# A change to a kernel

A Trainium2 kernel in Tile. Each change is traced through the code before it is run; then its result is given, and at the end why.

## The inputs

From the reference program:

~~~python
kernel_name = 'mk_gps_d2_gnn_r8_627e7e'
~~~

The reference program's inputs, by name, type and shape:

~~~text
x: float32 [1250, 512]
src: int32 [40000]
dst: int32 [40000]
edge_attr_64: float32 [40000, 64]
L0_gnn_W_l: float32 [512, 512]
L0_gnn_b_l: float32 [512]
L0_gnn_W_r: float32 [512, 512]
L0_gnn_gamma: float32 [512]
L0_gnn_beta: float32 [512]
L0_mix_W_qk: float32 [1024, 512]
L0_ffn_attn_norm_w: float32 [512]
L0_ffn_wq: float32 [512, 512]
L0_ffn_wk: float32 [512, 512]
L0_ffn_wv: float32 [512, 512]
L0_ffn_wo: float32 [512, 512]
L0_ffn_ffn_norm_w: float32 [512]
L0_ffn_router_w: float32 [512, 8]
L0_ffn_w1: float32 [8, 512, 2048]
L0_ffn_w2: float32 [8, 2048, 512]
L1_gnn_u: float32 [1, 16]
L1_gnn_W1: float32 [576, 1024]
L1_gnn_b1: float32 [1024]
L1_gnn_W2: float32 [1024, 512]
L1_gnn_b2: float32 [512]
L1_mix_w_qkv: float32 [512, 1536]
L1_mix_proj_mat: float32 [8, 64, 64]
L1_mix_w_proj: float32 [512, 512]
L1_mix_b_proj: float32 [512]
L1_ffn_router_w: float32 [512, 8]
L1_ffn_w1: float32 [8, 512, 256]
L1_ffn_b1: float32 [8, 256]
L1_ffn_w2: float32 [8, 256, 512]
L1_ffn_b2: float32 [8, 512]
~~~

## The kernel

This version passes the check below. Parts that the changes do not touch are left out, as marked.

~~~python
import contextlib
import numpy as np
import concourse.bass as bass
import concourse.tile as tile
from concourse import mybir
F32 = mybir.dt.float32
F32R = mybir.dt.float32r
F16 = mybir.dt.float16
BF16 = mybir.dt.bfloat16
I32 = mybir.dt.int32
U32 = mybir.dt.uint32
AF = mybir.ActivationFunctionType
OP = mybir.AluOpType
AX = mybir.AxisListType
PSUM = bass.MemoryType.PSUM
DRAM = bass.MemoryType.DRAM
IND = bass.IndirectOffsetOnAxis
P = 125
NT = 10
N = P * NT
D = 512
KB = D // 128
CH = ((0, 500), (500, 500), (1000, 250))
NE = 40000
EG = 80
EJ = 4
EW = 38
EH = 8
# ... lines 29 to 34 stand in the diff
    def __init__(self, tc, I, out, caps0, caps1, upto=99, dump=None):
        self.tc, self.nc, self.I, self.out = tc, tc.nc, I, out
        self.caps0, self.caps1 = caps0, caps1
        self.upto, self.dump = upto, dump or {}
        self.n = 0
    def pool(self, name, bufs=1, side=None, space=None):
        kw = {} if space is None else {"space": space}
        if side is not None:
            kw["side"] = side
        if space is not DRAM:
            kw["reuse_waits"] = "tile"
        return self.tc.tile_pool(name=name, bufs=bufs, **kw)
    def nm(self, s):
        self.n += 1
        return f"{s}_{self.n}"
    def split(self, hi, lo, src, hi_eng="act", lo_eng="dve"):
        nc = self.nc
        if hi_eng == "act":
            nc.scalar.activation(hi, src, AF.Copy)
        elif hi_eng == "dve":
            nc.vector.tensor_copy(hi, src)
        else:
            nc.gpsimd.tensor_copy(hi, src)
        e = nc.vector if lo_eng == "dve" else nc.gpsimd
        e.tensor_tensor(lo, src, hi.bitcast(F32), op=OP.subtract)
    def rsqrt(self, pool, v, scale, eps, w, tag=""):
        nc, p = self.nc, v.shape[0]
        t = lambda s, d=F32: pool.tile([128, w], d, tag="rs" + tag + s, name=self.nm("rs" + s))[:p]
        a, m, r, x, y = t("a"), t("m", I32), t("r", I32), t("x"), t("y")
        nc.vector.tensor_scalar(a, v, scale, eps, op0=OP.mult, op1=OP.add)
        nc.vector.tensor_scalar(m, a.bitcast(I32), 1, None, op0=OP.logical_shift_right)
        nc.vector.tensor_scalar(r, m, -1, 0x5F3759DF, op0=OP.mult, op1=OP.add)
        cur = r.bitcast(F32)
        for k in range(3):
            nxt = t(f"n{k}")
            nc.vector.tensor_tensor(x, cur, cur, op=OP.mult)
            nc.vector.scalar_tensor_tensor(y, x, -0.5, a, op0=OP.mult, op1=OP.mult)
            nc.vector.scalar_tensor_tensor(nxt, y, 1.5, cur, op0=OP.add, op1=OP.mult)
            cur = nxt
        return cur
    def load_w(self, raw_pool, pool, src, m, tag, dma=None, lo_eng="dve", hi_eng="act", kb=KB, raw_tag="wraw"):
        nc = self.nc
        hi = pool.tile([128, kb, m], F32R, tag=tag + "h", name=self.nm(tag + "h"))
        lo = pool.tile([128, kb, m], F32R, tag=tag + "l", name=self.nm(tag + "l"))
        for k in range(kb):
            raw = raw_pool.tile([128, m], F32, tag=raw_tag, name=self.nm(raw_tag))
            (dma or nc.sync).dma_start(raw, src[:, k, :])
            self.split(hi[:, k, :], lo[:, k, :], raw, lo_eng=lo_eng, hi_eng=hi_eng)
        return hi, lo
    def mm3(self, out, terms, start=True, stop=True):
        nc = self.nc
        seq = []
        for (ah, al), (bh, bl) in terms:
            seq += [(ah, bh), (ah, bl), (al, bh)]
        for i, (a, b) in enumerate(seq):
            nc.tensor.matmul(out, a, b, start=start and i == 0, stop=stop and i == len(seq) - 1)
# ... lines 91 to 93 left out
    def emit(self):
        nc, tc = self.nc, self.tc
        with contextlib.ExitStack() as es:
            self.const = es.enter_context(self.pool("const"))
            self.dram = es.enter_context(self.pool("dram", space=DRAM))
            c = self.const
            self.ident = c.tile([128, 128], F32, name="ident")
            nc.sync.dma_start(self.ident, self.I["ident"])
            C = self.C = {}
# ... lines 103 to 106 left out
            self.rdeg = self.dram.tile([1, N], F32, name="rdeg")
            self.B = self.dram.tile([EH * N, D + 4], F32, name="B")
            self.layer0()
    def layer0(self):
# ... lines 111 to 116 stand in the diff
                right = contextlib.ExitStack()
                pN = right.enter_context(self.pool("l0n", side="right"))
                self.xN = (pN.tile([P, NT, D], F32R, name="xNh"), pN.tile([P, NT, D], F32R, name="xNl"))
                pA = right.enter_context(self.pool("l0a", side="right"))
                self.A = pA.tile([P, N * NT], F16, name="A")
                self.front(pA)
                pM = e2.enter_context(self.pool("l0m"))
# ... lines 124 to 140 stand in the diff
            if "x2" in self.dump:
                nc.sync.dma_start(self.dump["x2"], self.acc)
            self.refill(self.B, max(self.caps1))
            self.edge_general()
            self.layer1()
    def edges(self, pA, one, wk, ps):
        nc, tc, I, ident = self.nc, self.tc, self.I, self.ident
# ... lines 148 to 150 left out
        tmp = ep.enter_context(self.pool("fre", side="right"))
        t = lambda s, w=P * EJ: tmp.tile([EG, w], F32, name="e" + s)
        sf, df, sh, sl, dr, ky, st = t("sf"), t("df"), t("sh"), t("sl"), t("dr"), t("ky"), t("st", 4)
# ... lines 154 to 159 left out
        nc.vector.tensor_reduce(st[:, 0:1], df, AX.X, OP.min)
        nc.vector.tensor_reduce(st[:, 1:2], df, AX.X, OP.max)
        nc.vector.tensor_scalar(st[:, 0:1], st[:, 0:1], float(N - EW), None, op0=OP.min)
        nc.vector.tensor_tensor(st[:, 2:3], st[:, 1:2], st[:, 0:1], op=OP.subtract)
        nc.vector.tensor_scalar(st[:, 3:4], st[:, 0:1], float(NT), None, op0=OP.mult)
        nc.vector.tensor_scalar(dr, df, st[:, 0:1], None, op0=OP.subtract)
        nc.vector.tensor_scalar(sh, sf, 1.0 / P, -62.0 / P, op0=OP.mult, op1=OP.add)
        nc.vector.tensor_scalar(sh, sh, MAGIC, None, op0=OP.add)
        nc.vector.tensor_scalar(sh, sh, MAGIC, None, op0=OP.subtract)
        nc.vector.scalar_tensor_tensor(sl, sh, -float(P), sf, op0=OP.mult, op1=OP.add)
        nc.vector.scalar_tensor_tensor(ky, dr, float(NT), sh, op0=OP.mult, op1=OP.add)
# ... lines 171 to 173 left out
        self.drd = self.dram.tile([P, EJ * EG], F32, name="drd")
# ... lines 175 to 177 left out
        for v, dst in ((ky, kyT), (sl, slT), (dr, drT)):
            pt = ps.tile([P, EJ, EG], F32, tag="mm", name=self.nm("pe"))
# ... lines 180 to 191 left out
        def group(g, psh):
# ... lines 193 to 200 left out
            with tc.issue_after(adds[-3].ins) if len(adds) > 2 else contextlib.nullcontext():
                at = nc.vector.value_load(base10[:, g:g + 1], min_val=0, max_val=(N - EW) * NT)
# ... lines 203 to 205 left out
    def front(self, pA):
        nc, tc, I = self.nc, self.tc, self.I
        A, ident, xT, xN = self.A, self.ident, self.xT, self.xN
        es = contextlib.ExitStack()
        one = es.enter_context(self.pool("fr1", bufs=1))
        wk = es.enter_context(self.pool("frw", bufs=2))
# ... lines 212 to 218 left out
        ph = contextlib.ExitStack()
        ph1 = [ph.enter_context(self.pool("frk", bufs=2)), ph.enter_context(self.pool("frk1"))]
        mv = one.tile([P, NT, 2], F32, name="mv")
        x = {}
        def norm(h):
            for i in range(5 * h, 5 * h + 5):
                x[i] = wk.tile([P, D], F32, tag="x", bufs=5, name=self.nm("x"))
                nc.sync.dma_start(x[i], I["x"][i * P:(i + 1) * P, :])
                s6 = wk.tile([P, 6], F32, tag="s6", name=self.nm("s6"))
                nc.vector.bn_stats(s6, x[i])
                nc.vector.bn_aggr(mv[:, i, :], s6)
            r = self.rsqrt(wk, mv[:, 5 * h:5 * h + 5, 1], 1.0, 1e-5, 5)
            for k in range(5):
                i = 5 * h + k
                xn = ph1[0].tile([P, D], F32, tag="xn", bufs=3, name=self.nm("xn"))
                nc.vector.tensor_scalar(xn, x[i], mv[:, i, 0:1], r[:, k:k + 1], op0=OP.subtract, op1=OP.mult)
                self.split(xN[0][:, i, :], xN[1][:, i, :], xn)
                pt = psm.tile([128, KB, P], F32, tag="mm", name=self.nm("tp"))
                for kb in range(KB):
                    nc.tensor.transpose(pt[:, kb, :], xn[:, kb * 128:(kb + 1) * 128], ident[:P, :P])
                s = slice(i * P, (i + 1) * P)
                self.split(xT[0][:, :, s], xT[1][:, :, s], pt)
# ... lines 241 to 247 left out
        W = {}
# ... lines 249 to 251 left out
        def mixk(i):
# ... lines 253 to 258 left out
            kh = ph1[0].tile([P, D], F32R, tag="kh", name=self.nm("kh"))
            kl = ph1[0].tile([P, D], F32R, tag="kl", name=self.nm("kl"))
# ... lines 261 to 268 left out
        def kvout():
            ps1 = psm.tile([128, KB, 2], F32, tag="mm", name="ksum")
# ... lines 271 to 313 left out
        def turn():
            ph.close()
            ph1[:] = [None, es.enter_context(self.pool("frq1"))]
            weights("q")
# ... lines 318 to 329 left out
    def neighbours(self, pA, mT):
        nc, tc, I = self.nc, self.tc, self.I
        A, xN = self.A, self.xN
        Av = A.rearrange("p (d s) -> p s d", s=NT)
        with contextlib.ExitStack() as es:
# ... lines 335 to 337 left out
            ps = es.enter_context(self.pool("psa", bufs=4, space=PSUM))
# ... lines 339 to 372 left out
    def general(self, mT, flag):
        nc, tc = self.nc, self.tc
        rv = nc.values_load(flag, min_val=0, max_val=1)
        BK, NB = 250, 8
        with contextlib.ExitStack() as es:
# ... lines 378 to 380 left out
            ps = es.enter_context(self.pool("psge", space=PSUM))
# ... lines 382 to 392 left out
            W = BK * NB // NT
            acc = one.tile([P, W, NT], F32, name="gacc")
            rd = one.tile([128, W], F32, name="grd")
            for o in list(range(0, N - W, W)) + [N - W]:
# ... lines 397 to 420 left out
                nc.scalar.dma_start(self.rdeg[:, o:o + W], rd[0:1, :])
                for m in range(KB):
                    w = slice(m * 128, (m + 1) * 128)
                    pt = ps.tile([128, W], F32, tag="m", name="gpm")
                    for k in range(2):
                        for s in range(NT):
                            nc.tensor.matmul(pt, self.xN[k].bitcast(F32)[:, s, w], acc[:, :, s],
                                             start=k == 0 and s == 0, stop=k == 1 and s == NT - 1)
                    a32 = wk.tile([128, W], F32, name="ga32")
                    nc.vector.tensor_tensor(a32, pt, rd, op=OP.mult)
                    self.split(mT[0][:, m, o:o + W], mT[1][:, m, o:o + W], a32)
    def gnn0(self, mT, hT):
        nc, tc, I, xT, ident = self.nc, self.tc, self.I, self.xT, self.ident
        with contextlib.ExitStack() as es:
            one = es.enter_context(self.pool("g01"))
            wk = es.enter_context(self.pool("g0w", bufs=2))
            ps = es.enter_context(self.pool("psg", bufs=4, space=PSUM))
            vec = one.tile([128, 3, KB], F32, name="gvec")
            nc.sync.dma_start(vec, I["gnn0v"])
            Wl = self.load_w(wk, one, I["wl"], D, "wl")
            Wr = self.load_w(wk, one, I["wr"], D, "wr")
            for m in range(KB):
                w = slice(m * 128, (m + 1) * 128)
                st = wk.tile([128, 3, 6], F32, tag="bst", name=self.nm("bst"))
                for c, (o, n) in enumerate(CH):
                    pt = ps.tile([128, 500], F32, tag="g", name=self.nm("g"))[:, :n]
                    self.mm3(pt, [((Y[0][:, kb, w], Y[1][:, kb, w]), (X[0][:, kb, o:o + n], X[1][:, kb, o:o + n]))
                                  for Y, X in ((Wr, xT), (Wl, mT)) for kb in range(KB)])
                    h = hT[:, m, o:o + n]
                    nc.scalar.activation(h, pt, AF.Relu, bias=vec[:, 0, m:m + 1])
                    nc.vector.bn_stats(st[:, c, :], h)
                mv = wk.tile([128, 2], F32, tag="bmv", name=self.nm("bmv"))
                nc.vector.bn_aggr(mv, st)
                r = self.rsqrt(wk, mv[:, 1:2], 1.0, 1e-5, 1)
                g = wk.tile([128, 2], F32, tag="bg", name=self.nm("bg"))
                nc.vector.tensor_tensor(g[:, 0:1], r, vec[:, 1, m:m + 1], op=OP.mult)
                nc.vector.tensor_tensor(g[:, 1:2], mv[:, 0:1], g[:, 0:1], op=OP.mult)
                nc.vector.tensor_tensor(g[:, 1:2], vec[:, 2, m:m + 1], g[:, 1:2], op=OP.subtract)
# ... lines 459 to 471 stand in the diff
            for o in range(0, NT, 2):
                ids = range(o, min(o + 2, NT))
# ... lines 474 to 480 stand in the diff
                        nc.tensor.transpose(pt[:, m * 128:(m + 1) * 128], hT[:, m, rows], ident)
                    nc.vector.tensor_tensor(r, pt, r, op=OP.add)
                    nc.sync.dma_start(acc[rows, :], r)
                    if "x1" in self.dump:
                        nc.sync.dma_start(self.dump["x1"][rows, :], r)
                    s6 = wk.tile([P, 6], F32, tag="s6", name=self.nm("s6"))
                    nc.vector.bn_stats(s6, r)
                    nc.vector.bn_aggr(mv[:, i, :], s6)
                    xs[i] = r
                rs = self.rsqrt(wk, mv[:, o:o + k, 1], 1.0, 1e-5, k)
                v = wk.tile([P, 2, 2], F32, tag="v", name=self.nm("v"))
                nc.vector.tensor_tensor(v[:, 0, :k], rs, rs, op=OP.mult)
                nc.vector.tensor_tensor(v[:, 0, :k], v[:, 0, :k], mv[:, o:o + k, 1], op=OP.mult)
# ... lines 494 to 502 stand in the diff
                        nc.tensor.transpose(pt[:, (i - o) * P:(i - o + 1) * P], ts[i][:, kb * 128:(kb + 1) * 128], ident[:P, :P])
                    h, l = (U[q][kb // 2][:, kb % 2, o * P:(o + k) * P] for q in range(2))
# ... lines 505 to 541 stand in the diff
                nc.vector.tensor_tensor(b[:, :, :X], pt[:, :4, X:], bc(cs[:, 1, i, :X], X), op=OP.mult)
                nc.vector.tensor_tensor(b[:, :, X:], pt[:, :4, :X], bc(cs[:, 1, i, X:], X), op=OP.mult)
                v = d["v"]
                for h in range(2):
# ... lines 546 to 562 stand in the diff
                mx = wk.tile([P, 10], F32, tag="mx", bufs=6, name=self.nm("mx"))
                for c, o in enumerate(range(0, n, CW)):
# ... lines 565 to 574 stand in the diff
                if k > 1:
                    nc.vector.tensor_reduce(mx[:, 3:4], mx[:, :k], AX.X, OP.max)
# ... lines 577 to 583 stand in the diff
                    nc.vector.tensor_reduce(mx[:, 8:9], mx[:, 5:5 + k], AX.X, OP.add)
                nc.vector.reciprocal(mx[:, 9:10], mx[:, 8:9] if k > 1 else mx[:, 5:6])
                return p, mx[:, 9:10]
# ... lines 587 to 598 stand in the diff
                            if full or not (a == 1 and b == 0):
                                u = (j + a) % 4 * P
                                nc.tensor.transpose(tp[:, a, b, :], ps[b][(j + a) // 4][:, u:u + P], ident[:P, :P])
                    if full:
                        self.split(ph, pl, tp)
                    else:
                        nc.gpsimd.memset(ph.bitcast(F32)[:, 1, 0, :], 0.0)
                        nc.gpsimd.memset(pl.bitcast(F32)[:, 1, 0, :], 0.0)
                        self.split(ph[:, 0], pl[:, 0], tp[:, 0])
                        self.split(ph[:, 1, 1], pl[:, 1, 1], tp[:, 1, 1])
                    for a in range(2):
                        for k, x in enumerate((ph, pl)):
                            nc.tensor.matmul(o, v[:, j + a, h, :], x[:, a].rearrange("p b c -> p (b c)"),
                                             start=j == 0 and a == 0 and k == 0, stop=j == last and a == 1 and k == 1)
                nc.scalar.activation(acc[main, :], o[other, :], AF.Copy)
                nc.vector.tensor_tensor(acc[main, :], o[main, :], acc[main, :], op=OP.add)
            def finish(hp, q, acc, rs):
# ... lines 616 to 645 stand in the diff
            nxt = first(0)
# ... lines 647 to 687 stand in the diff
        with self.pool("fill") as p:
            z = p.tile([116, D + 4], F32, name="z")
            nc.gpsimd.memset(z[:, :D], 0.0)
            nc.gpsimd.memset(z[:, D:], FAR)
            for e in range(EH):
                r = -(-most // 116)
                dst = self.B[e * N:e * N + 116 * r, :].rearrange("(p r) d -> p r d", r=r)
                nc.scalar.dma_start(dst, z.unsqueeze(1).to_broadcast([116, r, D + 4]))
    def refill(self, rows, most):
        nc = self.nc
        with self.pool("fill2") as p:
            z = p.tile([116, 4], F32, name="z2")
            nc.gpsimd.memset(z, FAR)
            for e in range(EH):
                r = -(-most // 116)
                dst = self.B[e * N:e * N + 116 * r, D:].rearrange("(p r) d -> p r d", r=r)
                nc.scalar.dma_start(dst, z.unsqueeze(1).to_broadcast([116, r, 4]))
    def moe(self, rt, caps, w1, w2, nf, fb, gelu, dst, bias=None, side=None):
        nc, tc, ident = self.nc, self.tc, self.ident
        CM = max(caps)
        _, ers = nc.values_load_multi_w_load_instructions(rt.erI, engines=[mybir.EngineType.SP], min_val=0, max_val=EH - 1)
        with contextlib.ExitStack() as es:
            wk = es.enter_context(self.pool("mow", bufs=2))
            psY = es.enter_context(self.pool("psY", space=PSUM))
            psH = es.enter_context(self.pool("psH", bufs=2, space=PSUM))
            psT = es.enter_context(self.pool("psX", bufs=2, space=PSUM))
            def piece(src, er, f, shape, name):
                raw = wk.tile([128, fb * D], F32, tag="raw", bufs=3, name=self.nm("raw"))
                nc.sync.dma_start(raw, src[bass.ds(er * nf + f, 1)].rearrange("o p x -> (o p) x"))
                p = [wk.tile([128, fb * D], F32R, tag="w" + h, bufs=3, name=self.nm(name + h)) for h in "hl"]
                self.split(p[0], p[1], raw)
                return [q.rearrange("p (a b) -> p a b", a=shape) for q in p]
            E = {}
            fillers = side(wk, psT) if side else []
            def take(r):
                er, cap = ers[r], caps[r]
                d = E[r] = dict(ts=[(o, min(128, cap - o)) for o in range(0, cap, 128)], gates=[], mine=[])
                X = d["X"] = [wk.tile([128, KB, CM], F32R, tag="x" + h, name=self.nm("x" + h)) for h in "hl"]
                for o, n in d["ts"]:
                    xr = wk.tile([128, D + 4], F32, tag="xr", bufs=4, name=self.nm("xr"))
                    nc.sync.dma_start(xr[:n], self.B[bass.ds(er * N + o, n), :])
                    tp = psT.tile([128, KB, 128], F32, tag="t", name=self.nm("xt"))
# ... lines 730 to 744 left out
            def hidden(r, f):
                d, cap, X = E[r], caps[r], E[r]["X"]
                A = piece(w1, ers[r], f, KB, "w1")
                d["w2"] = d.get("w2", {})
                d["w2"][f] = piece(w2, ers[r], f, fb, "w2")
                hT = [wk.tile([128, fb, CM], F32R, tag="h" + h, name=self.nm("h" + h)) for h in "hl"]
# ... lines 751 to 779 left out
            def give(r):
                d = E.pop(r)
                for (o, n), (gt, tk) in zip(d["ts"], d["gates"]):
                    tp = psT.tile([128, D], F32, tag="t", name=self.nm("yt"))
# ... lines 784 to 811 left out
    def overflow(self, rt, caps, w1, w2, nf, fb, gelu, dst, bias):
        nc, tc, C, ident = self.nc, self.tc, self.C, self.ident
        rv = nc.values_load(rt.flag, min_val=0, max_val=1)
        K = -(-(N - min(caps)) // P)
        with contextlib.ExitStack() as es:
# ... lines 817 to 819 left out
            ps = es.enter_context(self.pool("psov", bufs=2, space=PSUM))
# ... lines 821 to 827 left out
            want, at, on = (one.tile(W3, F32, name="ov" + s) for s in ("w", "a", "o"))
# ... lines 829 to 838 left out
            load = lambda t, w, engines, top: nc.values_load(flat(t)[:, bass.ds(w, 1)], engines=engines, min_val=0, max_val=top)
            with tc.For_i(0, EH * K, K) as ek:
# ... lines 841 to 846 left out
                with tc.For_i(0, K, 1) as k:
                    with tc.If(load(onI, ek + k, mybir.ALL_ENGINES, 1) > 0):
# ... lines 849 to 865 left out
                        uT = one.tile([128, KB, P], F32, name="ovu")
                        tp = ps.tile([128, KB, P], F32, tag="t", name="ovt")
# ... lines 868 to 872 left out
                        for f in range(nf):
# ... lines 874 to 877 left out
                            for q in range(fb):
                                ph = ps.tile([128, P], F32, tag="h", name="ovhp")
# ... lines 880 to 901 left out
    def edge_sums(self, wk, ps):
        nc, tc, I = self.nc, self.tc, self.I
# ... lines 904 to 912 left out
        def group(g):
            k = g % 2
            if k == 0:
                raw = wk.tile([P, 2 * EJ, 64], F32, tag="er", bufs=2, name=self.nm("er"))
# ... lines 917 to 924 left out
            with tc.issue_after(adds[-3].ins) if len(adds) > 2 else contextlib.nullcontext():
                at = nc.vector.value_load(self.baseI[:, g:g + 1], min_val=0, max_val=N - EW)
# ... lines 927 to 930 left out
        nc, tc, I, sT = self.nc, self.tc, self.I, self.sT
# ... lines 932 to 967 left out
    def layer1(self):
        nc, tc, I, ident, acc = self.nc, self.tc, self.I, self.ident, self.acc
        with contextlib.ExitStack() as es:
# ... lines 971 to 980 left out
            raw = lambda: wk.tile([128, D], F32, tag="raw", name=n_("raw"))
# ... lines 982 to 1013 left out
            S = [big.tile([128, N], F32R, name="S" + s) for s in "hl"]
            for o, n in CH:
                rd = wk.tile([128, 500], F32, tag="xs", bufs=4, name=n_("rd"))[:, :n]
# ... lines 1017 to 1031 left out
                    xs[i] = wk.tile([P, D], F32, tag="xs", bufs=4, name=n_("xs"))
# ... lines 1033 to 1104 left out
                    r = wk.tile([P, D], F32, tag="xs", bufs=4, name=n_("xs"))
# ... lines 1106 to 1110 left out
            rt = self.rt1 = Router(self, 1, I["rw1"])
            for c, (o, n) in enumerate(CH):
# ... lines 1113 to 1121 left out
                for b in range(o // P, (o + n) // P, 2):
# ... lines 1123 to 1144 left out
                        x3 = xs[i] = wk.tile([P, D], F32, tag="xs", bufs=4, name=n_("xs"))
# ... lines 1146 to 1153 left out
                    rs = self.rsqrt(wk, mv2[:, :, 1], 1.0, 1e-5, 2)
                    for i in (b, b + 1):
# ... lines 1156 to 1159 left out
                        uT = [so[:, k] for k in range(2)]
                        rt.tile(i, row, uT, wk, pst, psm, "m")
            rt.ranks(self.caps1, wk, psm, "m")
        self.moe(rt, self.caps1, I["moe1w1"], I["moe1w2"], 1, 2, AF.Gelu_apprx_tanh, self.out, bias=I["moe1b"])
class Router:
    def __init__(self, g, k, rw):
        nc, c, name = g.nc, g.const, f"r{k}"
        self.g, self.k = g, k
        t = lambda s, shape, d=F32: c.tile(shape, d, tag="rt" + s, name=name + s)
        self.w = [t("w" + s, [128, KB, EH], F32R) for s in "hl"]
        raw = t("raw", [128, KB, EH])
        nc.sync.dma_start(raw, rw)
        g.split(self.w[0], self.w[1], raw)
        self.acc = [t(f"acc{k}", [P, EH], BF16) for k in range(2)]
# ... lines 1174 to 1180 left out
    def tile(self, i, row, uT, wk, psT, ps1, pg="o"):
        g, nc, C = self.g, self.g.nc, self.g.C
        tp = psT.tile([128, KB, P], F32, tag="t", name=g.nm("rtp"))
        for kb in range(KB):
            nc.tensor.transpose(tp[:, kb, :], row[:, kb * 128:(kb + 1) * 128], g.ident[:P, :P])
        g.split(uT[0], uT[1], tp)
        pl = ps1.tile([P, EH], F32, tag=pg, name=g.nm("lg"))
        g.mm3(pl, [((uT[0][:, kb, :], uT[1][:, kb, :]), (self.w[0][:, kb, :], self.w[1][:, kb, :])) for kb in range(KB)])
        t = lambda s, shape, d=F32: wk.tile(shape, d, tag="r" + s, bufs=2, name=g.nm("r" + s))
        lg, m8, i8 = t("lg", [P, EH]), t("m8", [P, EH]), t("i8", [P, EH], U32)
        nc.vector.tensor_copy(lg, pl)
        nc.vector.max(m8, lg)
        nc.vector.max_index(i8, m8, lg)
        ix, gt, at, ri = t("ix", [P, 2]), t("gt", [P, 2]), t("at", [P, 2]), t("ri", [P, 2], I32)
        nc.vector.tensor_copy(ix, i8[:, :2])
        oh = t("oh", [P, 2, EH])
        nc.vector.tensor_tensor(oh, C["iota"][:P, :EH].unsqueeze(1).to_broadcast([P, 2, EH]),
                                ix.unsqueeze(2).to_broadcast([P, 2, EH]), op=OP.is_equal)
        sel = t("sel", [P, EH], BF16)
        nc.vector.tensor_tensor(sel, oh[:, 0, :], oh[:, 1, :], op=OP.add)
        pp = ps1.tile([P, EH], F32, tag=pg, name=g.nm("pp"))
        old, new = self.acc[i % 2], self.acc[(i + 1) % 2]
        nc.tensor.matmul(pp, C["tri"], sel, start=True, stop=False)
        nc.tensor.matmul(pp, C["one"][:, :P], old, start=False, stop=True)
        nc.vector.tensor_tensor(new, old, sel, op=OP.add)
        nc.vector.tensor_tensor(oh, oh, pp.unsqueeze(1).to_broadcast([P, 2, EH]), op=OP.mult)
        nc.vector.tensor_reduce(at, oh, AX.X, OP.add)
        nc.vector.scalar_tensor_tensor(ri, ix, float(N), at, op0=OP.mult, op1=OP.add)
        e2 = t("e2", [P, 2])
        nc.vector.tensor_tensor(e2[:, 0:1], m8[:, 1:2], m8[:, 0:1], op=OP.subtract)
        nc.scalar.activation(e2[:, 0:1], e2[:, 0:1], AF.Exp)
        nc.vector.tensor_scalar(e2[:, 1:2], e2[:, 0:1], 1.0, None, op0=OP.add)
        nc.vector.reciprocal(gt[:, 0:1], e2[:, 1:2])
        nc.vector.tensor_tensor(gt[:, 1:2], e2[:, 0:1], gt[:, 0:1], op=OP.mult)
        nc.gpsimd.tensor_copy(row[:, D:D + 1], C["tok"][:, i:i + 1])
        nc.gpsimd.tensor_copy(row[:, D + 1:D + 3], gt)
        nc.gpsimd.tensor_copy(row[:, D + 3:D + 4], ix[:, 0:1])
        for k in range(2):
            s = nc.gpsimd.indirect_dma_start(out=g.B[:, :], out_offset=IND(ap=ri[:, k:k + 1], axis=0), in_=row,
                                             in_offset=None)
            for q in self.scat:
                g.tc.declare_no_dep(s.ins, q.ins, reason="each row goes to a place of its own")
            self.scat.append(s)
    def ranks(self, caps, wk, ps1, pg="o"):
        g, nc, C = self.g, self.g.nc, self.g.C
        t = lambda s, shape: wk.tile(shape, F32, tag="k" + s, bufs=1, name=g.nm("k" + s))
        pc = ps1.tile([128, EH], F32, tag=pg, name=g.nm("pc"))
        nc.tensor.matmul(pc, C["one"], self.acc[NT % 2], start=True, stop=True)
        key, cm, cr = t("key", [128, EH]), t("cm", [128, EH, EH]), t("cr", [128, EH])
        iota = C["iota"][:, :EH]
        B3 = [128, EH, EH]
        b1 = lambda a: a.unsqueeze(1).to_broadcast(B3)
        b2 = lambda a: a.unsqueeze(2).to_broadcast(B3)
        nc.vector.tensor_copy(self.cnt, pc)
        nc.vector.scalar_tensor_tensor(key, self.cnt, float(EH), iota, op0=OP.mult, op1=OP.subtract)
        nc.vector.tensor_tensor(cm, b1(key), b2(key), op=OP.is_gt)
        nc.vector.tensor_reduce(self.rank, cm, AX.X, OP.add)
        r1 = t("r1", B3)
        nc.vector.tensor_tensor(r1, b1(self.rank), b2(iota), op=OP.is_equal)
        nc.vector.tensor_tensor(cm, r1, b1(iota), op=OP.mult)
        nc.vector.tensor_reduce(self.er, cm, AX.X, OP.add)
        nc.vector.tensor_copy(self.erI, self.er[0:1, :])
        nc.vector.tensor_tensor(cm, r1, b1(self.cnt), op=OP.mult)
        nc.vector.tensor_reduce(cr, cm, AX.X, OP.add)
        nc.vector.tensor_tensor(cr, cr, C["caps"][:, self.k, :], op=OP.is_gt)
        nc.vector.tensor_reduce(key[:, 0:1], cr, AX.X, OP.max)
        nc.vector.tensor_copy(self.flag, key[0:1, 0:1])
def emit(tc, I, out, caps0, caps1, **kw):
    Gps(tc, I, out, caps0, caps1, **kw).emit()
def layout(inputs):
    f = {k: np.asarray(v) for k, v in inputs.items()}
    rows = lambda w: np.ascontiguousarray(w.reshape(-1, 128, w.shape[-1]).transpose(1, 0, 2))
# ... lines 1253 to 1256 left out
    a["ident"] = np.eye(128, dtype=np.float32)
    a["iota16"] = np.tile(np.concatenate([np.arange(P), np.arange(EW * NT)]).astype(np.float16), (P, 1))
    a["wqk"] = rows(f["L0_mix_W_qk"].T)
    a["wl"] = rows(f["L0_gnn_W_l"].T)
    a["wr"] = rows(f["L0_gnn_W_r"].T)
    cols = lambda v: v.reshape(-1, 128).T
    a["gnn0v"] = np.ascontiguousarray(np.stack([cols(f["L0_gnn_" + k]) for k in ("b_l", "gamma", "beta")], 1))
    a["normw"] = cols(f["L0_ffn_attn_norm_w"])
    half = lambda w: w.reshape(D, 8, 32, 2).transpose(0, 1, 3, 2).reshape(D, 4, 128)
    qkv = np.concatenate([half(f["L0_ffn_wq"]), half(f["L0_ffn_wk"]), f["L0_ffn_wv"].reshape(D, 4, 128)], 2)
    a["wqkv"] = qkv.reshape(KB, 128, 4, 384).transpose(1, 2, 0, 3)
    a["wo"] = rows(f["L0_ffn_wo"])
    a["rope"] = rope()
    a["ffnw"] = f["L0_ffn_ffn_norm_w"].reshape(1, D)
    a["rw0"] = rows(f["L0_ffn_router_w"])
    a.update(constants())
    a["ea"] = f["edge_attr_64"].reshape(EG // 4, 4 * EJ, P, 64).transpose(0, 2, 1, 3).reshape(EG // 4, P, -1)
    qkv = f["L1_mix_w_qkv"]
    a["l1q"], a["l1k"], a["l1v"] = rows(qkv[:, :D].T), rows(qkv[:, D:2 * D].T), rows(qkv[:, 2 * D:])
    a["proj"] = f["L1_mix_proj_mat"].reshape(KB, 2, 64, 64).transpose(1, 2, 0, 3)
    a["wp"], a["b2"], a["bp"] = rows(f["L1_mix_w_proj"]), f["L1_gnn_b2"].reshape(1, D), f["L1_mix_b_proj"].reshape(1, D)
    w1 = f["L1_gnn_W1"]
    a["w1"], a["w1e"] = rows(w1[:D]), np.concatenate([w1[D:], w1[D:]])[:, None, :]
    a["w2"], a["b1"] = rows(f["L1_gnn_W2"]), cols(f["L1_gnn_b1"])
    a["rw1"] = rows(f["L1_ffn_router_w"])
    a["moe1w1"] = f["L1_ffn_w1"].reshape(EH, KB, 128, 256).transpose(0, 2, 1, 3).reshape(EH, 128, 1024)
    a["moe1w2"] = f["L1_ffn_w2"].reshape(EH, 2, 128, D).transpose(0, 2, 1, 3).reshape(EH, 128, 1024)
    bc = lambda b: b.reshape(EH, -1, 128).transpose(0, 2, 1)
# ... lines 1285 to 1297 stand in the diff
    import jax.numpy as jnp
    inv = 1.0 / 10000.0 ** (jnp.arange(0, 64, 2, dtype=jnp.float32) / 64)
    ang = np.asarray(jnp.arange(N, dtype=jnp.float32)[:, None] * inv[None, :])
    c, s = (np.asarray(f(ang)).astype(np.float32) for f in (jnp.cos, jnp.sin))
    t = np.stack([np.concatenate([c, c], 1), np.concatenate([-s, s], 1)])
    return t.reshape(2, NT, P, 64).transpose(2, 0, 1, 3)
def kernel(**inputs):
# ... lines 1305 to 1308 left out
    I = {k: nc.dram_tensor("in_" + k, a.shape, mybir.dt.from_np(a.dtype), kind="ExternalInput").ap() for k, a in arrays.items()}
    out = nc.dram_tensor("out", (N, D), F32, kind="ExternalOutput").ap()
# ... lines 1311 to 1314 left out
~~~

## The check

Each version is built for the chip and then run in the instruction-level simulator with its race detector on. The run must end, and the outputs must be finite and agree with the reference within bounds. A version can fail by a data race, a semaphore race, a deadlock, NaN or inf, wrong values, a read of memory that it has not written, or a refusal by the build. The simulator fills memory that was never written with NaN and refuses most reads of bytes that still belong to an earlier tile. Tile gives a tile its slot at its first write; tiles of one tag take their slots in the order in which the code first writes them, while other ready work may be reordered; a deadlock over slots is found when the kernel is built. The race detector takes semaphore waits and drains, with what follows from them, as order. Queue order serves between TensorE's matmuls and transposes, except in the row-tile case below; on another engine it does not order a compute instruction's write after an earlier compute instruction's read, whatever the distance. It also counts as data races, when nothing orders them, two engines on one PSUM bank and 32-partition quadrant, reads included; two matmuls from different row tiles of one tiling mode into one bank and quadrant; and two Pool instructions in which different Q7 cores both read or both write the same 16 partitions, the cores being counted from each operand's start partition. A wait on an engine's compute instruction covers its earlier compute instructions. Most reads of SBUF or PSUM bytes last written under another tensor's name are refused, padding included.

## Change 1, to the kernel above

~~~diff
--- before.py
+++ after.py
@@ -29,6 +29,8 @@
 MAGIC = 12582912.0
 FAR = 1048576.0
 CAP = 512
+BS, BT, BM = 4, 2, 1
+BP, BH, BR = 7, 3, 1
 CAPS0 = (464, 400, 384, 336, 304, 288, 288, 272)
 CAPS1 = (480, 400, 384, 352, 320, 304, 288, 272)
 class Gps:
@@ -111,6 +113,7 @@
         nc, tc, I = self.nc, self.tc, self.I
         with contextlib.ExitStack() as es:
             acc = self.acc = self.dram.tile([N, D], F32, name="acc")
+            self.t0 = self.dram.tile([N, D], F32, name="t0d")
             with contextlib.ExitStack() as e2:
                 pT = e2.enter_context(self.pool("l0t"))
                 xT = self.xT = (pT.tile([128, KB, N], F32R, name="xTh"), pT.tile([128, KB, N], F32R, name="xTl"))
@@ -124,17 +127,17 @@
                 mT = (pM.tile([128, KB, N], F32R, name="mTh"), pM.tile([128, KB, N], F32R, name="mTl"))
                 self.neighbours(pA, mT)
                 right.close()
+                self.at1 = es.enter_context(self.pool("at1", side="right"))
+                self.prepare()
                 hp = contextlib.ExitStack()
                 pH = hp.enter_context(self.pool("l0h", side="right"))
                 hT = pH.tile([128, KB, N], F32, name="hT")
                 self.gnn0(mT, hT)
             slots = es.enter_context(self.pool("slots", bufs=12))
-            hp2 = es.enter_context(self.pool("l0hh"))
-            H = self.H = hp2.tile([P, NT, D], F32, name="H")
-            U = self.pre0(hT, H, slots)
+            U = self.pre0(hT, slots)
             hp.close()
             self.fill(self.B, max(self.caps0 + self.caps1))
-            self.attention(U, H, slots)
+            self.attention(U, slots)
         with contextlib.ExitStack() as es:
             self.edge = es.enter_context(self.pool("edge"))
             self.moe(self.rt0, self.caps0, I["moe0w1"], I["moe0w2"], 4, 4, AF.Gelu, self.acc[:, :], side=self.edge_sums)
@@ -459,13 +462,13 @@
                 for o, n in CH:
                     h = hT[:, m, o:o + n]
                     nc.scalar.activation(h, h, AF.Identity, scale=g[:, 0:1], bias=g[:, 1:2])
-    def pre0(self, hT, H, slots):
+    def pre0(self, hT, slots):
         nc, tc, I, ident, acc = self.nc, self.tc, self.I, self.ident, self.acc
         U = [[slots.tile([128, 2, N], F32R, tag="s", name=f"u{k}{h}") for h in range(2)] for k in range(2)]
         with contextlib.ExitStack() as es:
             one = es.enter_context(self.pool("p01", side="right"))
             wk = es.enter_context(self.pool("p0w", bufs=2, side="right"))
-            ps = es.enter_context(self.pool("psp", bufs=3, space=PSUM))
+            ps = es.enter_context(self.pool("psp", bufs=2, space=PSUM))
             w = one.tile([128, KB], F32, name="nw")
             nc.sync.dma_start(w, I["normw"])
             mv = one.tile([P, NT, 2], F32, name="mv0")
@@ -474,7 +477,7 @@
                 k, xs, ts = len(ids), {}, {}
                 for i in ids:
                     rows = slice(i * P, (i + 1) * P)
-                    r = wk.tile([P, D], F32, tag="x1", bufs=4, name=self.nm("x1"))
+                    r = wk.tile([P, D], F32, tag="x1", bufs=3, name=self.nm("x1"))
                     nc.sync.dma_start(r, acc[rows, :])
                     pt = ps.tile([P, D], F32, tag="t", name=self.nm("gt"))
                     for m in range(KB):
@@ -494,9 +497,11 @@
                 r2 = self.rsqrt(wk, v[:, 0, :k], 1.0, 1e-5, k, "b")
                 for i in ids:
                     q = i - o
-                    nc.vector.tensor_scalar(H[:, i, :], xs[i], mv[:, i, 0:1], rs[:, q:q + 1], op0=OP.subtract, op1=OP.mult)
-                    ts[i] = wk.tile([P, D], F32, tag="t0", bufs=4, name=self.nm("t0"))
-                    nc.scalar.activation(ts[i], H[:, i, :], AF.Copy, scale=r2[:, q:q + 1])
+                    h = wk.tile([P, D], F32, tag="h0", bufs=3, name=self.nm("h0"))
+                    nc.vector.tensor_scalar(h, xs[i], mv[:, i, 0:1], rs[:, q:q + 1], op0=OP.subtract, op1=OP.mult)
+                    nc.scalar.dma_start(self.t0[i * P:(i + 1) * P, :], h)
+                    ts[i] = wk.tile([P, D], F32, tag="t0", bufs=3, name=self.nm("t0"))
+                    nc.scalar.activation(ts[i], h, AF.Copy, scale=r2[:, q:q + 1])
                 for kb in range(KB):
                     pt = ps.tile([128, 2 * P], F32, tag="u", name=self.nm("ut"))[:, :k * P]
                     for i in ids:
@@ -505,37 +510,41 @@
                     nc.scalar.activation(h, pt, AF.Copy, scale=w[:, kb:kb + 1])
                     nc.vector.scalar_tensor_tensor(l, pt, w[:, kb:kb + 1], h.bitcast(F32), op0=OP.mult, op1=OP.subtract)
         return U
-    def attention(self, U, H, slots):
+    def prepare(self):
+        nc, I, one = self.nc, self.I, self.at1
+        self.cs = one.tile([P, 2, NT, 64], F32, name="cs")
+        nc.sync.dma_start(self.cs, I["rope"])
+        self.mask, self.id16 = (one.tile([P, P], BF16, name=n) for n in ("mask", "id16"))
+        nc.sync.dma_start(self.mask, I["causal"])
+        nc.sync.dma_start(self.id16, I["ident16"])
+        self.pair = {}
+        self.load_pair(0)
+    def load_pair(self, hp):
+        self.pair[hp] = dict(W=self.load_w(self.at1, self.at1, self.I["wqkv"][:, hp], 384, "wa", raw_tag="waraw"))
+    def attention(self, U, slots):
         nc, tc, I, ident = self.nc, self.tc, self.I, self.ident
         HP, DH = 4, 64
         CW = 4 * P
+        cs, pair = self.cs, self.pair
         with contextlib.ExitStack() as es:
-            one = es.enter_context(self.pool("at1", side="right"))
+            one = self.at1
+            left = es.enter_context(self.pool("atl"))
+            aT = left.tile([128, HP, N], F32, name="aT")
             wk = es.enter_context(self.pool("atw", bufs=2, side="right"))
-            psS = es.enter_context(self.pool("psS", bufs=4, space=PSUM))
-            psT = es.enter_context(self.pool("psT", bufs=2, space=PSUM))
-            ps1 = es.enter_context(self.pool("ps1", bufs=1, space=PSUM))
-            cs = one.tile([P, 2, NT, DH], F32, name="cs")
-            nc.sync.dma_start(cs, I["rope"])
-            mask = one.tile([P, P], F32, name="mask")
-            nc.sync.dma_start(mask, I["causal"])
-            pair = {}
-            def load(hp):
-                W = self.load_w(wk, one, I["wqkv"][:, hp], 6 * DH, "wa", raw_tag="waraw")
-                pair[hp] = dict(W=W, **{n: slots.tile([128, 2, N] if n != "v" else [P, NT, 2, 128], F32R, tag="s",
-                                                      name=f"{n}{hp}") for n in ("q", "kh", "kl", "v")})
-            def load_o(hp):
-                raw = wk.tile([128, D], F32, tag="P", bufs=6, name=self.nm("wor"))
-                nc.sync.dma_start(raw, I["wo"][:, hp, :])
-                w = pair[hp]["wo"] = [one.tile([128, D], F32R, tag="wo" + s, name=self.nm("wo" + s)) for s in "hl"]
-                self.split(w[0], w[1], raw)
+            psS = es.enter_context(self.pool("psS", bufs=BS, space=PSUM))
+            psT = es.enter_context(self.pool("psT", bufs=BT, space=PSUM))
+            psM = es.enter_context(self.pool("psM", bufs=BM, space=PSUM))
+            psO = es.enter_context(self.pool("psO", bufs=8 - BS - BT - BM, space=PSUM))
+            def open_pair(hp):
+                pair[hp].update({n: slots.tile([128, 2, N] if n != "v" else [P, NT, 2, 128], F32R, tag="s", name=f"{n}{hp}")
+                                 for n in ("q", "kh", "kl", "v")})
             def project(hp, i):
                 d, t = pair[hp], slice(i * P, (i + 1) * P)
-                pt = ps1.tile([P, 6, DH], F32, tag="m", name=self.nm("pj"))
+                pt = psM.tile([P, 6, DH], F32, tag="m", name=self.nm("pj"))
                 self.mm3(pt, [((U[0][kb // 2][:, kb % 2, t], U[1][kb // 2][:, kb % 2, t]),
                                (d["W"][0][:, kb, :], d["W"][1][:, kb, :])) for kb in range(KB)])
-                a = wk.tile([P, 4, DH], F32, tag="ra", name=self.nm("ra"))
-                b = wk.tile([P, 4, DH], F32, tag="rb", name=self.nm("rb"))
+                a = one.tile([P, 4, DH], F32, tag="ra", bufs=2, name=self.nm("ra"))
+                b = one.tile([P, 4, DH], F32, tag="rb", bufs=2, name=self.nm("rb"))
                 X = DH // 2
                 bc = lambda ap, w: ap.unsqueeze(1).to_broadcast([P, 4, w])
                 nc.vector.tensor_tensor(a, pt[:, :4, :], bc(cs[:, 0, i, :], DH), op=OP.mult)
@@ -546,17 +555,19 @@
                     hi, lo = slice(h * DH, h * DH + DH), slice((1 - h) * DH, (1 - h) * DH + DH)
                     self.split(v[:, i, h, hi], v[:, i, h, lo], pt[:, 4 + h, :])
                 nc.gpsimd.tensor_tensor(a, a, b, op=OP.add)
-                g = wk.tile([P, 3, 2, 2, DH], F32R, tag="rg", bufs=1, name=self.nm("rg"))
+                g = one.tile([P, 3, 2, 2, DH], F32R, tag="rg", bufs=BR, name=self.nm("rg"))
                 nc.scalar.activation(g[:, 0, :, 0, :], a[:, 0:2, :], AF.Copy)
                 nc.gpsimd.tensor_tensor(g[:, 0, :, 1, :], a[:, 0:2, :], g.bitcast(F32)[:, 0, :, 0, :], op=OP.subtract)
                 kk = a[:, 2:4, :].unsqueeze(2).to_broadcast([P, 2, 2, DH])
                 nc.scalar.activation(g[:, 1], kk, AF.Copy)
                 nc.gpsimd.tensor_tensor(g[:, 2], kk, g.bitcast(F32)[:, 1], op=OP.subtract)
-                for n, name in enumerate(("q", "kh", "kl")):
-                    tp = psT.tile([128, 2, P], F32, tag="t", name=self.nm("qt"))
-                    for h in range(2):
-                        nc.tensor.transpose(tp[:, h, :], g.bitcast(F32)[:, n, h, :, :].rearrange("p a b -> p (a b)"), ident[:P, :P])
-                    nc.scalar.activation(d[name][:, :, t], tp, AF.Copy)
+                def turn():
+                    for n, name in enumerate(("q", "kh", "kl")):
+                        tp = psT.tile([128, 2, P], F32, tag="t", name=self.nm("qt"))
+                        for h in range(2):
+                            nc.tensor.transpose(tp[:, h, :], g.bitcast(F32)[:, n, h, :, :].rearrange("p a b -> p (a b)"), ident[:P, :P])
+                        self.turned = nc.scalar.activation(d[name][:, :, t], tp, AF.Copy)
+                return turn
             def scores(hp, h, i):
                 d, n = pair[hp], (i + 1) * P
                 blocks = []
@@ -565,10 +576,11 @@
                     e = min(o + CW, n)
                     w = e - o + (e - o) % 2
                     S = psS.tile([P, CW], F32, tag="S", name=self.nm("S"))
-                    for k, name in enumerate(("kh", "kl")):
-                        nc.tensor.matmul(S[:, :w], d["q"][:, h, i * P:(i + 1) * P], d[name][:, h, o:o + w], start=k == 0, stop=k == 1)
+                    q = d["q"][:, h, i * P:(i + 1) * P]
+                    nc.tensor.matmul(S[:, :w], q, d["kh"][:, h, o:o + w], start=True, stop=False)
                     if e == n:
-                        nc.vector.tensor_tensor(S[:, e - o - P:e - o], S[:, e - o - P:e - o], mask, op=OP.add)
+                        nc.tensor.matmul(S[:, e - o - P:e - o], self.id16, self.mask, start=False, stop=False)
+                    nc.tensor.matmul(S[:, :w], q, d["kl"][:, h, o:o + w], start=False, stop=True)
                     nc.vector.tensor_reduce(mx[:, c:c + 1], S[:, :e - o], AX.X, OP.max)
                     blocks.append((S, e - o))
                 k = len(blocks)
@@ -577,7 +589,7 @@
                 nc.vector.tensor_scalar(mx[:, 4:5], mx[:, 3:4] if k > 1 else mx[:, 0:1], -0.125, None, op0=OP.mult)
                 p = []
                 for c, (S, w) in enumerate(blocks):
-                    t = wk.tile([P, CW], F32, tag="P", bufs=6, name=self.nm("P"))
+                    t = wk.tile([P, CW], F32, tag="P", bufs=BP, name=self.nm("P"))
                     nc.scalar.activation(t[:, :w], S[:, :w], AF.Exp, bias=mx[:, 4:5], scale=0.125, accum_out=mx[:, 5 + c:6 + c])
                     p.append(t)
                 if k > 1:
@@ -587,12 +599,12 @@
             def values(hp, h, q, ps, acc):
                 v, main = pair[hp]["v"], slice(h * DH, h * DH + DH)
                 other = slice((1 - h) * DH, (1 - h) * DH + DH)
-                o = ps1.tile([128, 2 * P], F32, tag="o", name=self.nm("o"))
+                o = psO.tile([128, 2 * P], F32, tag="o", name=self.nm("o"))
                 last = 2 * q
                 for j in range(0, 2 * q + 2, 2):
                     tp = psT.tile([P, 2, 2, P], F32, tag="t", name=self.nm("pt"))
-                    ph = wk.tile([P, 2, 2, P], F32R, tag="ph", bufs=3, name=self.nm("ph"))
-                    pl = wk.tile([P, 2, 2, P], F32R, tag="pl", bufs=3, name=self.nm("pl"))
+                    ph = wk.tile([P, 2, 2, P], F32R, tag="ph", bufs=BH, name=self.nm("ph"))
+                    pl = wk.tile([P, 2, 2, P], F32R, tag="pl", bufs=BH, name=self.nm("pl"))
                     full = j < last
                     for a in range(2):
                         for b in range(2):
@@ -616,30 +628,31 @@
                 tp = psT.tile([128, 2 * P], F32, tag="t", name=self.nm("rt"))
                 for b in range(2):
                     nc.tensor.transpose(tp[:, b * P:(b + 1) * P], rs[b].rearrange("p a b -> p (a b)"), ident[:P, :P])
-                nc.vector.tensor_tensor(acc, acc, tp, op=OP.mult)
-                at = [wk.tile([128, 2 * P], F32R, tag="at" + s, name=self.nm("at" + s)) for s in "hl"]
-                self.split(at[0], at[1], acc, lo_eng="pool")
-                w = pair[hp]["wo"]
-                for b in range(2):
-                    i, t = 2 * q + b, slice(b * P, (b + 1) * P)
-                    pt = ps1.tile([P, D], F32, tag="m", name=self.nm("wo"))
-                    self.mm3(pt, [((at[0][:, t], at[1][:, t]), w)])
-                    nc.vector.tensor_tensor(H[:, i, :], pt, H[:, i, :], op=OP.add)
-            load(0)
+                nc.vector.tensor_tensor(aT[:, hp, 2 * q * P:(2 * q + 2) * P], acc, tp, op=OP.mult)
             items = [(hp, q, h) for hp in range(HP) for q in range(5) for h in range(2)]
+            open_pair(0)
             todo = [(0, i) for i in range(NT)]
+            turns, later = [], []
             st = {}
+            def some(n):
+                for _ in range(n):
+                    if todo:
+                        turns.append(project(*todo.pop(0)))
+            def turn_all():
+                while turns:
+                    turns.pop(0)()
             def first(n):
                 hp, q, h = items[n]
                 while todo and todo[0] <= (hp, 2 * q + 1):
-                    project(*todo.pop(0))
+                    some(1)
+                turn_all()
                 if h == 0:
                     st["rs"] = [wk.tile([P, 2, DH], F32, tag="rs", bufs=4, name=self.nm("rs")) for b in range(2)]
                     st["acc"] = wk.tile([128, 2 * P], F32, tag="oa", name=self.nm("oa"))
                 ps = []
                 for b in range(2):
                     p, r = scores(hp, h, 2 * q + b)
-                    nc.vector.tensor_copy(st["rs"][b][:, h, :], r.to_broadcast([P, DH]))
+                    nc.gpsimd.tensor_copy(st["rs"][b][:, h, :], r.to_broadcast([P, DH]))
                     ps.append(p)
                 return ps, st["acc"], st["rs"]
             post = None
@@ -647,41 +660,70 @@
             for n, (hp, q, h) in enumerate(items):
                 if q == 0 and h == 0:
                     if hp + 1 < HP:
-                        load(hp + 1)
+                        self.load_pair(hp + 1)
+                        open_pair(hp + 1)
                         todo += [(hp + 1, i) for i in range(NT)]
-                    load_o(hp)
-                    if hp + 1 == HP:
-                        post = self.ffn0_in(H, slots, wk, ps1, psT)
+                    else:
+                        post = self.ffn0_in(aT, slots, wk, psM, psT, later)
+                some(2 if hp == 0 else 1)
                 cur = nxt
                 if n + 1 < len(items):
                     nxt = first(n + 1)
-                if todo:
-                    project(*todo.pop(0))
                 values(hp, h, q, cur[0], cur[1])
+                for k, u in [z for z in later if z[0] <= n]:
+                    u()
+                later[:] = [z for z in later if z[0] > n]
                 if h == 1:
                     finish(hp, q, cur[1], cur[2])
                     if post:
-                        post(2 * q)
-            self.rt0.ranks(self.caps0, wk, ps1)
-    def ffn0_in(self, H, slots, wk, ps1, psT):
+                        post(n, 2 * q)
+            for k, u in later:
+                u()
+            self.rt0.ranks(self.caps0, wk, psM, "m")
+    def ffn0_in(self, aT, slots, wk, psM, psT, later):
         nc, I, acc = self.nc, self.I, self.acc
         fw = slots.tile([P, D], F32, tag="s", name="fw")
-        nc.sync.dma_start(fw, I["ffnw"].to_broadcast([P, D]))
+        wraw = slots.tile([128, KB, D], F32, tag="s", name="woraw")
+        with self.tc.issue_after(self.turned.ins):
+            nc.scalar.dma_start(wraw, I["wo"])
+            nc.scalar.dma_start(fw, I["ffnw"].to_broadcast([P, D]))
+        wo = [slots.tile([128, KB, D], F32R, tag="s", name="wo" + s) for s in "hl"]
+        for k in range(KB):
+            self.split(wo[0][:, k], wo[1][:, k], wraw[:, k])
         rt = self.rt0 = Router(self, 0, I["rw0"])
-        def pair(o):
-            rows = slots.tile([P, 2, D + 4], F32, tag="s", name=self.nm("rows"))
+        def pair(n, o):
+            at = slots.tile([128, 2, KB, 2 * P], F32R, tag="s", name=self.nm("at"))
+            a = aT[:, :, o * P:(o + 2) * P]
+            hi = nc.scalar.activation(at[:, 0], a, AF.Copy)
+            nc.gpsimd.tensor_tensor(at[:, 1], a, at.bitcast(F32)[:, 0], op=OP.subtract)
+            HR = slots.tile([P, 2, 2 * D + 4], F32, tag="s", name=self.nm("H"))
+            H, rows = HR[:, :, D + 4:], HR[:, :, :D + 4]
+            t = slice(o * P, (o + 2) * P)
+            with self.tc.issue_after(hi.ins):
+                nc.scalar.dma_start(H, self.t0[t, :].rearrange("(k p) d -> p k d", p=P))
             sq = wk.tile([P, 2], F32, tag="sq", name=self.nm("sq"))
-            for k in range(2):
-                h, t = H[:, o + k, :], slice((o + k) * P, (o + k + 1) * P)
+            def out(k):
+                pt = psM.tile([P, D], F32, tag="m", name=self.nm("wo"))
+                s = slice(k * P, (k + 1) * P)
+                self.mm3(pt, [((at[:, 0, hp, s], at[:, 1, hp, s]), (wo[0][:, hp], wo[1][:, hp])) for hp in range(KB)])
+                h, t = H[:, k, :], slice((o + k) * P, (o + k + 1) * P)
+                nc.vector.tensor_tensor(h, pt, h, op=OP.add)
                 if "attn0" in self.dump:
                     nc.sync.dma_start(self.dump["attn0"][t, :], h)
                 nc.gpsimd.dma_start(acc[t, :], h, accum_op=OP.add)
                 nc.scalar.activation(rows[:, k, :D], h, AF.Square, accum_out=sq[:, k:k + 1])
-            rs = self.rsqrt(wk, sq, 1.0 / D, 1e-5, 2)
-            for k in range(2):
-                nc.vector.scalar_tensor_tensor(rows[:, k, :D], H[:, o + k, :], rs[:, k:k + 1], fw, op0=OP.mult, op1=OP.mult)
-                uT = slots.tile([128, 2, KB, P], F32R, tag="s", name=self.nm("uT"))
-                rt.tile(o + k, rows[:, k, :], (uT[:, 0], uT[:, 1]), wk, psT, ps1)
+            def norm():
+                out(0)
+                out(1)
+                rs = self.rsqrt(wk, sq, 1.0 / D, 1e-5, 2)
+                for k in range(2):
+                    nc.vector.scalar_tensor_tensor(rows[:, k, :D], H[:, k, :], rs[:, k:k + 1], fw, op0=OP.mult, op1=OP.mult)
+            def choose(k):
+                uT = at.rearrange("p a b c -> p (a b c)")[:, k * 1000:(k + 1) * 1000].rearrange("p (a b c) -> p a b c", a=2, b=KB)
+                rt.tile(o + k, rows[:, k, :], (uT[:, 0], uT[:, 1]), wk, psT, psM, "m")
+            later.append((n + 1, norm))
+            later.append((n + 2, lambda: choose(0)))
+            later.append((n + 3, lambda: choose(1)))
         return pair
     def fill(self, rows, most):
         nc = self.nc
@@ -1285,13 +1327,13 @@
     a["moe1b"] = np.concatenate([bc(f["L1_ffn_b1"]), bc(f["L1_ffn_b2"])], 2)
     a["moe0w1"] = f["L0_ffn_w1"].reshape(EH, KB, 128, 4, 512).transpose(0, 3, 2, 1, 4).reshape(EH * 4, 128, 2048)
     a["moe0w2"] = f["L0_ffn_w2"].reshape(EH, 4, 4, 128, D).transpose(0, 1, 3, 2, 4).reshape(EH * 4, 128, 2048)
-    a["causal"] = np.triu(np.full((P, P), -1e9, np.float32), 1)
     return {k: np.ascontiguousarray(v) for k, v in a.items()}
 def constants():
     import ml_dtypes
     b = ml_dtypes.bfloat16
     full = lambda v, p: np.tile(np.asarray(v, np.float32).reshape(1, -1), (p, 1))
     return {"c_iota": full(np.arange(EH), 128), "c_tri": np.triu(np.ones((P, P), np.float32), 1).astype(b),
+            "causal": np.triu(np.full((P, P), -2.0 ** 30, np.float32), 1).astype(b), "ident16": np.eye(P, dtype=np.float32).astype(b),
             "c_one": np.ones((P, 128), b), "c_caps": full([CAPS0, CAPS1], 128).reshape(128, 2, EH),
             "iota32": full(np.arange(EW), P), "iota250": full(np.arange(250), P), "c_tok": np.arange(N, dtype=np.float32).reshape(NT, P).T}
 def rope():
~~~

### Trace

1. Hunks in order.
- Constants BS, BT, BM = 4, 2, 1 and BP, BH, BR = 7, 3, 1.
- `layer0`: DRAM tile `t0d`. Pool `at1` opens on the right before `gnn0`, with `prepare()`. The resident `H` goes.
- `pre0`: `psp` bufs 3→2, `x1` and `t0` 4→3, new tag `h0`. `h` goes to DRAM.
- `prepare`/`load_pair`: rope, bf16 mask and identity, and W in `at1`.
- `attention`: `aT` in `atl`; PSUM pools psS, psT, psM, psO. `project` returns a deferred `turn`.
- `scores`: the mask becomes a matmul. `P`, `ph` and `pl` take their counts from the constants.
- `finish` writes `aT`. The `rs` copy moves to Pool.
- `ffn0_in`: wo, `at` and `HR` come from tag "s"; `norm` and `choose` are deferred.
- `layout`/`constants`: `causal` becomes bf16 and `ident16` is new.

2. PSUM. psS 4 + psT 2 + psM 1 + psO `8 - BS - BT - BM` = 1 gives 8 banks. The largest tiles are `[P, D]` F32 = 2048 B and `[P,2,2,P]` = 2000 B, each within one bank. `psp` has tags t and u with two bufs, so 4 banks. All fits.

3. Does the mask matmul compute the right thing? `matmul(S[:, e-o-P:e-o], self.id16, self.mask)` gives id.T @ mask = mask, K=125, M=125, both bf16 in SBUF. `triu(...,1)` puts -2^30 where key > query, and 2^30 is exact in bf16. For i=0: w = 125+1 = 126. The kh matmul with start=True covers 0:126, the mask adds on 0:125, and kl adds on 0:126 with stop. For i=9, the last block is o=1000, e=1250, w=250, mask on 125:250. The first matmul set the written bits of every column the mask touches, so it accumulates, as the Trainium skill's PSUM page states. No second group opens in that bank meanwhile. Masked scores near -1e9 give exp 0, and each row has an unmasked diagonal, so the maximum is normal. K of 125 and of 128 both span the full array, hence no different row tiles.

4. Odd widths. For even i, column n of kh/kl belongs to tile i+1. `while todo and todo[0] <= (hp, 2*q+1): some(1)` followed by `turn_all()` runs before `scores`. Both halves of the split project are therefore emitted in time, and the column is written.

5. Can the deferred turn deadlock on `rg` with bufs=1? `first(0)` runs project(0,0), project(0,1), then both turns. g of (0,1) needs g of (0,0) released, which needs the transposes of turn 0. Those need only psT slots and g0, not g1. The three psT tiles of turn 0 rotate over two slots through ACT copies; those copies do not depend on g1, and ready work may pass the stalled write. At n=0, `some(2)` queues (0,2),(0,3), and `first(1)` turns them. At n=3, (0,8),(0,9); n=4..8 takes pair 1; n=10..19 takes pair 2; n=20..29 takes pair 3. No more than two are ever pending, and nothing stands between them and `turn_all`. `a` and `b` have two bufs and psM one, and their readers sit in the same project. No cycle.

6. W with one slot. `load_pair(1)` at n=0 writes `wah` while (0,2)..(0,9) still read the old W. Those projects depend on neither W1 nor `waraw`, so W1 merely waits for (0,9) at n=3. The first user of W1 is at n=4. `waraw` rotates in order behind it. Only a delay.

7. Slots "s", 12 in all. U 4 + pair hp 4 + pair hp+1 4 = 12. v2 is first written at n=10, after the last `values` of pair 0 at n=9. At n=30 U is free, since (3,9) went at n=29, and so is pair 2: 8 free. `wraw`, `fw`, `woh`, `wol` take 4, and `wraw` returns after its splits, so 5 serve `at` and `HR`. post at n=31 takes 2 and at n=33 takes 2; choose(1) of the first comes at n=34, before post at n=35. Enough.

8. Deferred calls. post(31): norm 32, choose(0) 33, choose(1) 34. At n=34 the list holds choose(1) of the first pair, then norm of the second, in that order. After n=39 the remainder is one choose(1), then norm, choose(0), choose(1). Router accumulator order 0..9 holds, and `ranks` comes last.

9. `at` reused as uT. `at` is 2*4*250 = 2000 elements, and uT takes 0:1000 and 1000:2000 as [2,4,125]. The `mm3` reads in `out(0)` and `out(1)` are emitted in norm, before either choose. It is the same tile, so the write-after-read is tracked.

10. `HR` is [P,2,1028]: rows 0:516, H 516:1028. H is filled from `t0` as `(k p) d -> p k d`. The rearrangement is on the DRAM side and SBUF partitions stay in dim 0. `t0` rows were written in `pre0` for all ten tiles with the same value that H held. Row columns D..D+3 are written by Pool copies before the scatter. Nothing unwritten is read.

11. `aT[:, hp, ...]` is written by every `finish`. post follows finish at hp=3, so all four blocks exist. wo `[128, KB, D]` block hp matches `wo[0][:, hp]`, and the sum over pairs is formed once. The values agree.

12. Do `mask` and `id16` share a tag? The same unnamed-tag form stands in `want, at, on = (one.tile(W3...name="ov" + s)...)` and the edge lambda `t`, whose tiles are live together in a bufs=1 pool. The name therefore separates tags. The loading lines for constants are left out; `iota32` already sits there beside the `c_` keys.

13. Pool operands: `rs` copies from `mx` in SBUF, and `at[:,1]` from `aT`; both start at partition 0, so each core keeps its own partitions. `psM` with tag "m" serves pl, then pp; `lg` is copied out of pl before pp needs the bank.

14. Space in attention, in bytes: slots 12*10240 = 122880; aT 20000; at1 5120+512+12288+1536+4096+3072 = 26624; atw 14112+12096+2048+2048 plus about 2240 of small tags = 32544. The total is 202048 against about 212,800 usable, leaving about 10.8 KB for `const`. Its printed tiles are small (ident 512, tri and one about 250 each), though some lines are left out. `pre0`: 122880+26624+20000+18432 plus small tags is about 190 KB. Both seem to fit.

15. Right-side stack order: `at1`, then `l0h`, then p01/p0w. The latter close, `hp.close()` follows, then atw opens. Nested properly.

16. Weighing. No fault was found. The riskiest new access is the deferred turn over the single `rg` buffer, closed by `turn_all()` directly after at most two projects. Remaining risk is the unseen size of `const` and builder handling of the early-opened `at1`. The forecast is a pass.

Verdict before the run: it passes the check (chance of passing: 79 in 100).

### Result

The version passed the check.

## Why change 1 passed

A near version deadlocked:

~~~text
DeadlockException: Deadlock detected!
Tile r1acc0_22831 (needed by I-22833, InstMemset from kernel.py::1212) is waiting for a slot of tag 'rtacc0' of pool 'const' (bufs=1); all of that tag's slots are held by r0acc0_11097.
Tile r1wh_22825 (needed by I-22829, InstActivation from kernel.py::55) is waiting for a slot of tag 'rtwh' of pool 'const' (bufs=1); all of that tag's slots are held by r0wh_11091.
Tile H_1887_11277 (needed by I-11278, InstDMACopy from kernel.py::698) is waiting for a slot of tag 's' of pool 'slots' (bufs=12); all of that tag's slots are held by at_1886_11274, fw_11077, kh3_9849, kl3_9850, q3_9848, u00_6688, u01_6689, u10_6690, u11_6691, v3_9851, woh_11081, wol_11082.
[cut]
~~~

From that version to this one (the hunks that bear on the fault; 2 others are left out):

~~~diff
--- before.py
+++ after.py
@@ -666,5 +666,5 @@
                     else:
                         post = self.ffn0_in(aT, slots, wk, psM, psT, later)
-                some(1)
+                some(2 if hp == 0 else 1)
                 cur = nxt
                 if n + 1 < len(items):
@@ -693,9 +694,12 @@
         def pair(n, o):
             at = slots.tile([128, 2, KB, 2 * P], F32R, tag="s", name=self.nm("at"))
-            self.split(at[:, 0], at[:, 1], aT[:, :, o * P:(o + 2) * P], lo_eng="pool")
-            H = slots.tile([P, 2, D], F32, tag="s", name=self.nm("H"))
+            a = aT[:, :, o * P:(o + 2) * P]
+            hi = nc.scalar.activation(at[:, 0], a, AF.Copy)
+            nc.gpsimd.tensor_tensor(at[:, 1], a, at.bitcast(F32)[:, 0], op=OP.subtract)
+            HR = slots.tile([P, 2, 2 * D + 4], F32, tag="s", name=self.nm("H"))
+            H, rows = HR[:, :, D + 4:], HR[:, :, :D + 4]
             t = slice(o * P, (o + 2) * P)
-            nc.sync.dma_start(H, self.t0[t, :].rearrange("(k p) d -> p k d", p=P))
-            rows = slots.tile([P, 2, D + 4], F32, tag="s", name=self.nm("rows"))
+            with self.tc.issue_after(hi.ins):
+                nc.scalar.dma_start(H, self.t0[t, :].rearrange("(k p) d -> p k d", p=P))
             sq = wk.tile([P, 2], F32, tag="sq", name=self.nm("sq"))
             def out(k):
@@ -716,5 +720,5 @@
                     nc.vector.scalar_tensor_tensor(rows[:, k, :D], H[:, k, :], rs[:, k:k + 1], fw, op0=OP.mult, op1=OP.mult)
             def choose(k):
-                uT = slots.tile([128, 2, KB, P], F32R, tag="s", name=self.nm("uT"))
+                uT = at.rearrange("p a b c -> p (a b c)")[:, k * 1000:(k + 1) * 1000].rearrange("p (a b c) -> p a b c", a=2, b=KB)
                 rt.tile(o + k, rows[:, k, :], (uT[:, 0], uT[:, 1]), wk, psT, psM, "m")
             later.append((n + 1, norm))
~~~

The easiest place to break is the twelve-slot tag `s` at the last head pair. Per slot count, `ffn0_in` and the first `post` (n=31) need `fw`, `woh`, `wol`, `at` and `H` beside the four pair-3 tiles. They fit only if U's four slots are free.

`some(2 if hp == 0 else 1)` ensures that. Pair 0 ends at n=3 and pair 1 at n=8; pairs 2 and 3 take n=10..19 and n=20..29, so (3,9) is U's last reader before n=30. Eight slots are then free.

The near version had `some(1)`: pair 0 ended at n=7, pair 1 at n=17, pair 2 at n=27 and pair 3 only at n=37. Its message lists exactly this: four `u` tiles, `q3`, `kh3`, `kl3`, `v3`, `fw`, `woh`, `wol` and `at_1886` hold all 12, and `H_1887` waits. The cycle likely closes through the single `psM` bank: the add `pt, h` that empties it needs H, while the projections that would release U queue for the same tag. The `r1…` tiles are waiting behind that.

Merging `rows` into `HR` and putting `uT` inside `at` cuts later demand; alone, they leave H's wait in place (not run). The rules are Tile's: a slot at first write, tags in code order.

On a chip. No chip run of this version is shown, and a pass in the simulator leaves that open.

The trace in hindsight. The forecast was right. Step 7 decided it: "U is free, since (3,9) went at n=29", supported by step 5's schedule of projections. The recount agrees: 8 free at n=30, 5 left for `at` and `HR` after `wraw` returns, and 4 used by two pairs before choose(1) at n=34 releases the first. The byte sum of 202048 also recounts.



Step 16 ranked the single `rg` buffer as riskiest, while the near run points to U's slots. Step 12 rested on inference from other tiles and on left-out loading lines, step 14 on the unseen size of `const`. The pass settles those doubts for the build and simulator: mask and identity do not collide harmfully, and the space fits.

To carry over. When late-phase buffers are moved into a slot pool still holding an earlier phase's operands, run the deferred-work schedule by hand to find the last reader of those operands, and count slots at each later tile, not only the first.
